# A change to a kernel

A Trainium2 kernel in raw Bass. Each change is traced through the code before it is run; then its result is given, and at the end why.

## The inputs

From the reference program:

~~~python
kernel_name = 'mk_adaln_d2_jaxref_r8_4572e6'
~~~

The reference program's inputs, by name, type and shape:

~~~text
L0_attn_x: float32 [2, 1024, 128]
L0_attn_W_r: float32 [128, 128]
L0_attn_b_r: float32 [128]
L0_attn_W_k: float32 [128, 128]
L0_attn_b_k: float32 [128]
L0_attn_W_v: float32 [128, 128]
L0_attn_b_v: float32 [128]
L0_attn_W_td: float32 [128, 128]
L0_attn_b_td: float32 [128]
L0_attn_global_decay: float32 [128]
L0_ffn_wqkv: float32 [2, 128, 1536]
L0_ffn_q_scale: float32 [2, 64]
L0_ffn_k_scale: float32 [2, 64]
L0_ffn_wo: float32 [2, 512, 128]
L0_ffn_ln_g: float32 [2, 128]
L0_ffn_ln_b: float32 [2, 128]
L0_ffn_w1: float32 [2, 128, 682]
L0_ffn_b1: float32 [2, 682]
L0_ffn_w2: float32 [2, 341, 128]
L0_ffn_b2: float32 [2, 128]
L0_c: float32 [2, 128]
L0_wmod: float32 [128, 768]
L1_attn_nu_log: float32 [64]
L1_attn_theta_log: float32 [64]
L1_attn_gamma_log: float32 [64]
L1_attn_B_re: float32 [64, 128]
L1_attn_B_im: float32 [64, 128]
L1_attn_C_re: float32 [128, 64]
L1_attn_C_im: float32 [128, 64]
L1_attn_D: float32 [128, 128]
L1_ffn_router_w: float32 [8, 128]
L1_ffn_router_bias: float32 [8]
L1_ffn_sw1: float32 [128, 256]
L1_ffn_sw3: float32 [128, 256]
L1_ffn_sw2: float32 [256, 128]
L1_ffn_ew1: float32 [8, 128, 128]
L1_ffn_ew2: float32 [8, 128, 128]
L1_c: float32 [2, 128]
L1_wmod: float32 [128, 768]
~~~

## The kernel

This version passes the check below. Parts that the changes do not touch are left out, as marked.

~~~python
from contextlib import ExitStack
import numpy as np
import concourse.bass as bass
from concourse import mybir
F32 = mybir.dt.float32
BF16 = mybir.dt.bfloat16
I32 = mybir.dt.int32
ALU = mybir.AluOpType
ACT = mybir.ActivationFunctionType
AX = mybir.AxisListType
P = 128
B, T = 2, 1024
NTOK = B * T
NT = NTOK // P
GW = 512
NG = NTOK // GW
GPB = NG // B
# ... lines 18 to 21 left out
INNER = H * DH
# ... lines 23 to 54 left out
def program(nc, a, out):
    with ExitStack() as ctx:
# ... lines 57 to 72 left out
        wlru = sb("wlru", [P, 5, P])
        wcs = sb("wcs", [P, 2, P])
        wsh = sb("wsh", [P, 2, 256])
# ... lines 76 to 78 left out
        before = sb("before", [P, NE, NE])
# ... lines 80 to 86 left out
        sc = sb("sc", [P, 16])
# ... lines 88 to 91 left out
        hsA = sb("hsA", [P, NTOK])
# ... lines 93 to 100 left out
        tcos = big[:, 5, T:]
        tsin = sb("tsin", [P, T])
# ... lines 103 to 108 left out
        hn = sb("hn", [P, 2, GW])
        sq = sb("sq", [P, 2 * INNER])
        ra = sb("ra", [P, 4 * INNER])
        rb = sb("rb", [P, 2 * INNER])
# ... lines 113 to 126 left out
        gel = sb("gel", [P, 2, GW])
        hg = sb("hg", [P, 3, GW])
# ... lines 129 to 134 left out
        psQK = ps("psQK", [P, 2, GW])
        psS = ps("psS", [P, 2, GW])
        psO = ps("psO", [P, 2, GW])
        psT0 = ps("psT0", [P, GW])
        psT1 = ps("psT1", [P, GW])
        names = """ld_x0 ld_x1 ld_x2 ld_x3 ld_wm ld_ew ld_c ld_wr ld_wa ld_wq ld_wl ld_lru ld_moe ld_out st_out
            init silu_c mod_mm mod_fin sc_ready
            ln_t1 ln_var ln_rstd ln_norm ln_t2 ln_out
# ... lines 143 to 149 left out
            bu_mm bu_half lru_g lru_m1 lru_m2 lru_a y_done xmid_ready
            rt_mm sig_done pairs_ready better_ready comb_ready sh_mm sh_act sh_h ey_done eh_mm eh_act ey_used acc_done
# ... lines 152 to 154 left out
        def gsl(g):
            return slice(g * GW, (g + 1) * GW)
        def bof(g):
            return g // GPB
        def ln_no(stage, g):
            return stage * NG + g
        def stat_bank(n):
            if n >= 4 * NG:
                bank = psS[:, 1, :] if late_kind(n) else psT0[:, :]
            elif n in (2 * NG, 3 * NG):
                bank = psQK[:, 1, :]
            else:
                bank = psS[:, 0, :] if n // NG == 1 and n % 2 else psT0[:, :]
            return bank.rearrange("p (n d) -> p n d", n=TPG)
        def stat_flat(n):
            return stat_bank(n).rearrange("p n d -> p (n d)")
        def w2_bank(l, g):
# ... lines 172 to 184 stand in the diff
            return max([k + 1 for k in range(4 * NG, n) if late_kind(k) == late_kind(n)], default=4 * NG)
        def tile(i):
            return slice(i * P, (i + 1) * P)
        LEAD = 3
        def has(i):
            return 0 <= i < NT
        def slot(h):
            return (h % 2) * 4 + h // 2
        def lows(n):
            return n // 2 + 1
        def ups(n):
            return sum(1 for m in range(n % 2, n + 1, 2) if m % NT != NT - 1)
        sg = sq[:, 0:P].rearrange("p (n e) -> p n e", n=NT)
        sel = sq[:, P:2 * P].rearrange("p (n e) -> p n e", n=NT)
        comb = sq[:, 2 * P:3 * P].rearrange("p (n e) -> p n e", n=NT)
        den = sq[:, 3 * P:3 * P + NT]
# ... lines 201 to 206 stand in the diff
            xr = a["x"].rearrange("b t d -> (b t) d").rearrange("(n p) d -> p n d", p=P)
            for g in range(NG):
                sp.dma_start(xt[:, g * TPG:(g + 1) * TPG, :], xr[:, g * TPG:(g + 1) * TPG, :]).then_inc(s[f"ld_x{g}"], 16)
            sp.dma_start(wmod[:, :, :], a["wmod"]).then_inc(s["ld_wm"], 16)
            sp.dma_start(wrkv[:, :, :], a["wrkv"]).then_inc(s["ld_wr"], 16)
            sp.dma_start(identb[:, :], a["identb"]).then_inc(s["ld_wa"], 16)
            sp.dma_start(ropeb[:, :, :, :], a["rope"]).then_inc(s["ld_wa"], 16)
            sp.dma_start(masks[:, :, :], a["masks"]).then_inc(s["ld_wa"], 16)
            sp.dma_start(qks[:, :, :, :], a["qks"].to_broadcast([P, 2, 2, DH])).then_inc(s["ld_wa"], 16)
            sp.dma_start(tvec, a["tvec"].to_broadcast([P, T])).then_inc(s["ld_lru"], 16)
            sp.dma_start(wlru[:, :, :], a["wlru"]).then_inc(s["ld_lru"], 16)
# ... lines 218 to 225 left out
            for l in range(LAYERS):
# ... lines 227 to 235 left out
                if l == 0:
                    for dst, name in ((wsh[:, :, :], "wsh"), (wsh2[:, :, :], "wsh2"), (wrt[:, :], "wrt"),
                                      (before[:, :, :], "before")):
                        sp.dma_start(dst, a[name]).then_inc(s["ld_moe"], 16)
                    sp.dma_start(rbias[:, :], a["rbias"].to_broadcast([P, NE])).then_inc(s["ld_moe"], 16)
# ... lines 241 to 246 left out
            for g in range(NG):
                sp.wait_ge(s["out_ready"], TPG * (g + 1))
                sp.dma_start(outr[:, g * TPG:(g + 1) * TPG, :], big[:, 4, gsl(g)].rearrange("p (n d) -> p n d", n=TPG)).then_inc(s["st_out"], 16)
            sp.wait_ge(s["st_out"], 16 * NG)
        @block.scalar
        def _(act):
# ... lines 253 to 256 left out
            act.activation(silc[:, :], vec[:, V_C:V_C + 4], ACT.Silu).then_inc(s["silu_c"], 1)
            def ln_norm(n, src=None):
                act.wait_ge(s["ln_rstd"], n + 1)
                if n >= 2:
                    act.wait_ge(s["ln_t2"], n - 1)
                src = stat_bank(n) if src is None else src
                for k in range(TPG):
                    act.activation(lnx[:, n % 2, k, :], src[:, k, :], ACT.Identity, bias=nmr[:, n % 2, k:k + 1],
                                   scale=rst[:, n % 2, k:k + 1]).then_inc(s["ln_norm"], 1)
            def ln_out(n, dst, scale, bias):
                act.wait_ge(s["ln_t2"], n + 1)
                act.activation(dst, out_bank(n), ACT.Identity, bias=bias, scale=scale).then_inc(s["ln_out"], 1)
            def mixer_norm(g):
                ln_norm(ln_no(0, g), xt[:, g * TPG:(g + 1) * TPG, :])
            def mixer_out(g):
                act.wait_ge(s["xT_fill"], g + 1)
                act.activation(x_cm[:, gsl(g)], psT0[:, :], ACT.Copy).then_inc(s["xT_evac"], 1)
                if g == 0:
                    act.wait_ge(s["mod_fin"], 1)
                b = bof(g)
                ln_out(ln_no(0, g), hsA[:, gsl(g)], mod[:, 0, CA, b:b + 1], mod[:, 0, SA, b:b + 1])
# ... lines 278 to 280 left out
            for g in range(NG):
                act.wait_ge(s["kv_mm"], 2 * g + 1)
                own.one(act.activation(ek[:, gsl(g)], psS[:, g % 2, :], ACT.Exp, bias=vec[:, V_BK:V_BK + 1]))
                if g == 0:
                    act.wait_ge(s["sc_ready"], 1)
                act.activation(ek[:, gsl(g)], ek[:, gsl(g)], ACT.Identity, bias=0.0, scale=sc[:, 1:2]).then_inc(s["ek_ready"], 1)
                act.wait_ge(s["ek_ready"], g + 1)
                act.activation(gek[:, gsl(g)], ek[:, gsl(g)], ACT.Identity, bias=sc[:, 3:4], scale=sc[:, 2:3]).then_inc(s["gek_ready"], 1)
# ... lines 289 to 292 left out
            for g in range(NG):
                act.wait_ge(s["r_mm"], g + 1)
                own.one(act.activation(rsg[:, gsl(g)], psQK[:, g % 2, :], ACT.Sigmoid, bias=vec[:, V_BR:V_BR + 1]))
                act.activation(rsg[:, gsl(g)], rsg[:, gsl(g)], ACT.Copy, scale=20.0).then_inc(s["r_ready"], 1)
            def squares_k(n):
# ... lines 298 to 300 left out
                act.activation(sq[:, INNER:], psQK[:, 1, :], ACT.Square).then_inc(s["sq_k"], 1)
            def squares_q(n):
# ... lines 303 to 305 left out
                act.activation(sq[:, 0:INNER], psQK[:, 0, :], ACT.Square).then_inc(s["sq_q"], 1)
            def stack_out(g):
                b = bof(g)
                ln_out(ln_no(1, g), z[:, gsl(g)], mod[:, 0, CB, b:b + 1], mod[:, 0, SB, b:b + 1])
            ln_norm(ln_no(1, 0))
            for g in range(NG):
                stack_out(g)
                if g + 1 < NG:
                    ln_norm(ln_no(1, g + 1))
# ... lines 315 to 319 left out
            def v_copy(n):
# ... lines 321 to 325 left out
                elif n == 0:
                    act.wait_ge(s["x_mixed"], NG)
                act.activation(vB[:, u, :], psO[:, 1, :], ACT.Copy).then_inc(s["v_evac"], 1)
            def p_turned(n, hb):
                act.wait_ge(s["pT_fill"], 2 * n + hb + 1)
                act.activation(pT[:, 4 * hb:4 * hb + 4, :], four((psT0, psT1)[hb]), ACT.Copy).then_inc(s["pT_evac"], 1)
            def q_turned(n):
                act.wait_ge(s["qT_fill"], n + 1)
                act.wait_ge(s["s_done"], 2 * n)
                act.activation(qT[:, :, :], four(psT0), ACT.Copy).then_inc(s["qT_evac"], 1)
            def k_turned(n):
                act.wait_ge(s["kT_fill"], n + 1)
                act.activation(kT2[:, :, n % 2::2, :], psT1[:, :].rearrange("p (c w t) -> p c w t", c=4, w=2),
                               ACT.Copy).then_inc(s["kT_evac"], 1)
            def o_turned(n):
                act.wait_ge(s["oT_fill"], n + 1)
                act.activation(oT[:, :, tile(n % NT)], four(psO[:, 0, :]), ACT.Copy).then_inc(s["oT_evac"], 1)
            def exps(n, hb):
# ... lines 344 to 346 left out
                for c in range(4):
                    k = 4 * hb + c
                    act.activation(prob[:, k, :], psS[:, hb, c * P:(c + 1) * P], ACT.Exp, bias=nmx[:, k:k + 1],
                                   accum_out=sums[:, n % 2, k:k + 1]).then_inc(s["p_ready"], 1)
            def attention(l, i):
# ... lines 352 to 355 left out
                if i == NT - 1:
                    ln_norm(ln_no(2 + l, 0))
# ... lines 358 to 369 left out
            def mlp_ln_out(l, g):
                ln_out(ln_no(2 + l, g), hn[:, g % 2, :], vec[:, V_LNG + l:V_LNG + l + 1], vec[:, V_LNB + l:V_LNB + l + 1])
            def mlp_gelus(l, g):
                for j, (o, m) in enumerate(HCH):
                    if j == 1 and g + 1 < NG:
                        ln_norm(ln_no(2 + l, g + 1))
                    elif j == 1 and l + 1 == LAYERS:
                        ln_norm(late_ln(0, 0))
# ... lines 378 to 382 left out
                    act.activation(gel[0:m, k % 2, :], psS[0:m, k % 2, :], ACT.Gelu, bias=vec[0:m, c:c + 1]).then_inc(s["gelu_done"], 1)
            for l in range(LAYERS):
# ... lines 385 to 394 left out
                if l == 0:
                    act.wait_ge(s["tabs_phase"], 1)
                    act.activation(tcos, tcos, ACT.Sin, scale=TWO_PI).then_inc(s["tabs_ready"], 1)
                    act.activation(tsin[:, :], tsin[:, :], ACT.Sin, scale=sc[:, 8:9]).then_inc(s["tabs_ready"], 1)
            def lru_out(g):
                b = bof(g)
                ln_out(late_ln(0, g), hn[:, g % 2, :], mod[:, 1, CA, b:b + 1], mod[:, 1, SA, b:b + 1])
            def expert_out(g):
                b = bof(g)
                ln_out(late_ln(1, g), hsA[:, gsl(g)], mod[:, 1, CB, b:b + 1], mod[:, 1, SB, b:b + 1])
            def shared_silu(k):
# ... lines 406 to 430 stand in the diff
                    k = g * NE + e
                    act.wait_ge(s["eh_mm"], k + 1)
                    if k >= 2:
                        act.wait_ge(s["ey_done"], NG + k - 1)
                    else:
                        act.wait_ge(s["sh_h"], 2 * NG)
                    act.activation(gel[:, k % 2, :], psQK[:, k % 2, :], ACT.Gelu).then_inc(s["eh_act"], 1)
        @block.gpsimd
        def _(pool):
# ... lines 440 to 445 left out
            def ln_rstd(n):
                pool.wait_ge(s["ln_var"], n + 1)
                if n >= 2:
                    pool.wait_ge(s["ln_norm"], TPG * (n - 1))
                own.one(pool.tensor_tensor(rst[:, n % 2, :], mv[:, n % 2, :, 1], half[:, 0:TPG], ALU.pow))
                pool.tensor_tensor(nmr[:, n % 2, :], nmean[:, n % 2, :], rst[:, n % 2, :], ALU.mult).then_inc(s["ln_rstd"], 1)
            def rope_tables(l):
                for c in range(4):
# ... lines 454 to 456 left out
                    if c % 2 == 0:
                        i = pool.tensor_tensor(dst, src, scl.unsqueeze(1).to_broadcast([P, 8, DH]), ALU.mult)
                    else:
                        r = scl.rearrange("p (a d) -> p a d", a=2)[:, ::-1, :]
                        i = pool.tensor_tensor(dst.rearrange("p n (a d) -> p n a d", a=2),
                                               src.rearrange("p n (a d) -> p n a d", a=2),
                                               r.unsqueeze(1).to_broadcast([P, 8, 2, DH // 2]), ALU.mult)
# ... lines 464 to 466 left out
            own.did(pool.tensor_tensor(sc[:, 0:1], fr[:, 0:1], vec[:, V_BTD:V_BTD + 1], ALU.pow))
            own.did(pool.tensor_tensor(sc[:, 2:3], fr[:, 0:1], vec[:, V_GD:V_GD + 1], ALU.pow))
            own.one(pool.tensor_scalar(fr[:, 1:2], vec[:, V_BTD:V_BTD + 1], 0.0, -T / 2, ALU.max, ALU.mult))
            own.one(pool.tensor_tensor(sc[:, 1:2], fr[:, 0:1], fr[:, 1:2], ALU.pow))
            pool.tensor_scalar(sc[:, 3:4], sc[:, 1:2], 1e-6, 0.0, ALU.mult, ALU.add).then_inc(s["sc_ready"], 1)
            ln_rstd(ln_no(0, 0))
            ln_rstd(ln_no(0, 1))
            for dst, src in ((4, V_NU), (5, V_TH), (6, V_GAM)):
                own.did(pool.tensor_tensor(sc[:, dst:dst + 1], fr[:, 0:1], vec[:, src:src + 1], ALU.pow))
            own.sync()
            own.one(pool.tensor_scalar(fr[:, 2:3], sc[:, 4:5], -1.0, 0.0, ALU.mult, ALU.add))
            own.one(pool.tensor_tensor(sc[:, 7:8], fr[:, 0:1], fr[:, 2:3], ALU.pow))
            for g in range(2, NG):
                ln_rstd(ln_no(0, g))
            def quotient(g):
                c = gsl(g)
                pool.wait_ge(s["rcp_ready"], g + 1)
                pool.tensor_tensor(ekv[:, c], ekv[:, c], gek[:, c], ALU.mult).then_inc(s["quot_ready"], 1)
            def current(g):
                c = gsl(g)
# ... lines 487 to 489 left out
            for g in range(NG):
                pool.wait_ge(s["gek_ready"], g + 1)
                pool.wait_ge(s["sb_ready"], g + 1)
                pool.tensor_tensor(gek[:, gsl(g)], gek[:, gsl(g)], sbb[:, gsl(g)], ALU.add).then_inc(s["den_ready"], 1)
# ... lines 494 to 498 left out
                elif g == 2:
# ... lines 500 to 508 left out
            th = sc[:, 5:6]
# ... lines 510 to 514 left out
            def phase_scalars():
                pool.wait_ge(s["ld_lru"], 32)
                ts(sc[:, 8:9], vec[:, V_SGN:V_SGN + 1], TWO_PI, 0.0, ALU.mult, ALU.add)
# ... lines 518 to 529 left out
            def phase_whole():
                ts(tcos[:, :], tvec, c(8), 0.0, ALU.mult, ALU.add)
                ts(tsin[:, :], tcos[:, :], MAGIC, -MAGIC, ALU.add, ALU.add)
            def phase_turns():
                tt(tcos[:, :], tcos[:, :], tsin[:, :], ALU.subtract)
                ts(tsin[:, :], tvec, c(9), 0.0, ALU.mult, ALU.add)
                tt(tsin[:, :], tcos[:, :], tsin[:, :], ALU.add)
            def phase_sine():
                ts(tcos[:, :], tsin[:, :], MAGIC, -MAGIC, ALU.add, ALU.add)
                tt(tsin[:, :], tsin[:, :], tcos[:, :], ALU.subtract)
                ts(tcos[:, :], tsin[:, :], 1.0, 0.25, ALU.mult, ALU.add)
            def phase_cosine():
                ts(tvec, tcos[:, :], MAGIC, -MAGIC, ALU.add, ALU.add)
                pool.tensor_tensor(tcos[:, :], tcos[:, :], tvec, ALU.subtract).then_inc(s["tabs_phase"], 1)
                ts(c(10), sc[:, 6:7], vec[:, V_SGN:V_SGN + 1], 1.0, ALU.mult, ALU.mult)
                ts(c(11), c(10), -1.0, 0.0, ALU.mult, ALU.add)
                ts(wcs[:, 0, :], wlru[:, 2, :], c(10), 0.0, ALU.mult, ALU.add)
                ts(wcs[:, 1, :], wlru[:, 3, :], c(11), 0.0, ALU.mult, ALU.add)
            for g in range(NG):
                ln_rstd(ln_no(1, g))
            def heads(x):
                return x.rearrange("p (h d) -> p h d", h=H)
            def rope_sum(n, part):
                r = slice(part * INNER, (part + 1) * INNER)
# ... lines 554 to 556 left out
                pool.tensor_tensor(o, o, rb[:, r], ALU.add).then_inc(s["sum_" + name], 1)
# ... lines 558 to 563 left out
            def k_normed(n):
# ... lines 565 to 568 left out
                pool.tensor_tensor(heads(qkn[:, INNER:]), heads(ra_k[n % 2]), rn[:, 8:16].unsqueeze(2).to_broadcast([P, H, DH]),
# ... lines 570 to 579 left out
            for l in range(LAYERS):
# ... lines 581 to 585 left out
                ln_rstd(ln_no(2 + l, 0))
                if l == 0:
                    phase_turns()
                ln_rstd(ln_no(2 + l, 1))
                if l == 0:
                    pool.wait_ge(s["rope_k"], 2 * NT)
                    pool.wait_ge(s["rope_q"], 2 * NT)
                    rope_tables(1)
                ln_rstd(ln_no(2 + l, 2))
                if l == 0:
                    phase_sine()
                ln_rstd(ln_no(2 + l, 3))
                if l == 0:
# ... lines 599 to 617 stand in the diff
        @block.vector
        def _(dve):
            own = Steps(dve, s["dve"])
            def ln_stats(n, src):
                if n >= 2:
                    dve.wait_ge(s["ln_norm"], TPG * (n - 1))
                for k in range(TPG):
                    own.did(dve.bn_stats(st6[:, k, :], src[:, k, :]))
# ... lines 626 to 639 left out
            def modulation(k):
                dve.wait_ge(s["mod_mm"], k + 1)
                own.one(dve.tensor_copy(mod[:, k, :, :], psQK[:, k, 0:12].rearrange("p (k n) -> p k n", k=6)))
# ... lines 643 to 651 left out
            def ln(n):
                dve.wait_ge(s["ln_t1"], n - NG + 1)
                ln_stats(n, stat_bank(n))
            for g in range(2, NG):
                mixer_stats(g)
            for g in range(NG):
                c = gsl(g)
                ekvp = psO[:, g % 2, :]
# ... lines 660 to 664 left out
                td = sc[:, 0:1].to_broadcast([P, GW])
                last = g * GW - 1
                first = g % GPB == 0
                dve.tensor_tensor_scan(sbb[:, c], td, ek[:, c], 0.0 if first else sbb[:, last:last + 1],
                                       ALU.mult, ALU.add).then_inc(s["sb_ready"], 1)
                own.did(dve.tensor_tensor_scan(sab[:, c], td, ekvp, 0.0 if first else sab[:, last:last + 1],
                                               ALU.mult, ALU.add))
                own.sync()
                dve.scalar_tensor_tensor(out=ekv[:, c], in0=ekvp, scalar=sc[:, 2:3], in1=sab[:, c],
# ... lines 674 to 735 left out
            def add_spikes(g):
                b, o = bof(g), (g % GPB) * GW
                own.one(dve.tensor_scalar(ekv[:, gsl(g)], ph[:, b, 1 + o:1 + o + GW], -1.0, mod[:, 0, GA, b:b + 1],
                                          ALU.is_lt, ALU.mult))
                dve.wait_ge(s["xT_evac"], g + 1)
                dve.tensor_tensor(x_cm[:, gsl(g)], x_cm[:, gsl(g)], ekv[:, gsl(g)], ALU.add).then_inc(s["x_mixed"], 1)
            add_spikes(0)
            add_spikes(1)
            ln(ln_no(1, 0))
            add_spikes(2)
            ln(ln_no(1, 1))
            add_spikes(3)
            dve.wait_ge(s["x_mixed"], NG)
            def shifted(dst, src, g, name):
                o = g * GW
                dve.tensor_copy(dst[0:64, o:o + GW], src[0:64, o:o + GW]).then_inc(s[name], 1)
                w = GW - (g % GPB == GPB - 1)
                dve.tensor_copy(dst[64:128, o + 1:o + 1 + w], src[64:128, o:o + w]).then_inc(s[name], 1)
            own.did(dve.memset(hsA[64:128, T:T + 1], 0.0))
            own.did(dve.memset(hsA[64:128, 0:1], 0.0))
# ... lines 756 to 760 left out
            def rope_products(n, part):
# ... lines 762 to 767 left out
                r = slice(part * INNER, (part + 1) * INNER)
                o = (ra_q, ra_k)[part][n % 2]
                at8 = n % (NT // B)
                dve.tensor_tensor(heads(o), heads(psQK[:, part, :]),
                                  rope[:, at8, 2 * part, :].unsqueeze(1).to_broadcast([P, H, DH]),
                                  ALU.mult).then_inc(s["rope_" + name], 1)
                dve.tensor_tensor(rb[:, r].rearrange("p (h a d) -> p h a d", h=H, a=2),
                                  psQK[:, part, :].rearrange("p (h a d) -> p h a d", h=H, a=2)[:, :, ::-1, :],
                                  rope[:, at8, 2 * part + 1, :].rearrange("p (a d) -> p a d", a=2).unsqueeze(1)
                                  .to_broadcast([P, H, 2, DH // 2]), ALU.mult).then_inc(s["rope_" + name], 1)
# ... lines 778 to 788 left out
            def q_normed(n):
# ... lines 790 to 793 left out
                dve.tensor_tensor(heads(qkn[:, 0:INNER]), heads(ra_q[n % 2]), rn[:, 0:8].unsqueeze(2).to_broadcast([P, H, DH]),
                                  ALU.mult).then_inc(s["q_ready"], 1)
            def negmax(n, hb):
                dve.wait_ge(s["s_done"], 2 * n + hb + 1)
                dve.tensor_reduce(nmx[:, 4 * hb:4 * hb + 4], psS[:, hb, :].rearrange("p (h k) -> p h k", h=4),
                                  AX.X, ALU.max, negate=True).then_inc(s["negmax"], 1)
            def o_scaled(n):
# ... lines 801 to 804 left out
                dve.tensor_tensor(osb[:, :].rearrange("p (c e d) -> p c e d", c=4, e=2),
                                  psO[:, 0, :].rearrange("p (c e d) -> p c e d", c=4, e=2),
                                  orc[:, :].rearrange("p (e c) -> p c e", e=2).unsqueeze(3).to_broadcast([P, 4, 2, DH]),
# ... lines 808 to 814 left out
            for g in range(NG):
# ... lines 816 to 818 left out
                dve.wait_ge(s["ln_out"], ln_no(1, g) + 1)
                shifted(hsA, z, g, "hsA_ready")
                if g + 2 < NG:
                    ln(ln_no(1, g + 2))
            def mid(l, g):
                n = l * NG + g
                dve.wait_ge(s["wo_done"], n + 1)
                dve.tensor_tensor(z[:, gsl(g)], z[:, gsl(g)], psQK[:, 0, :], ALU.add).then_inc(s["zmid"], 1)
                dve.wait_ge(s["zmid"], n + 1)
                shifted(hsM, z, g, "hsM_ready")
            def attention(l, i):
# ... lines 830 to 840 left out
                if i == NT - 2:
                    ln(ln_no(2 + l, 0))
# ... lines 843 to 850 left out
            for l in range(LAYERS):
                for i in range(-LEAD, NT):
                    attention(l, i)
                def gated(g, j):
# ... lines 855 to 862 left out
                    dve.scalar_tensor_tensor(out=hg[0:m, j, :], in0=psO[0:m, k % 2, :], scalar=vec[0:m, c:c + 1],
                                             in1=gel[0:m, k % 2, :], op0=ALU.add, op1=ALU.mult).then_inc(s["hg_done"], 1)
                for g in range(NG):
                    n = l * NG + g
                    if g + 1 < NG:
                        ln(ln_no(2 + l, g + 1))
                    elif l + 1 < LAYERS:
                        dve.wait_ge(s["rope_ready"], 4 * (l + 2))
                        qk_first((l + 1) * NT)
                    else:
                        ln(late_ln(0, 0))
# ... lines 874 to 878 left out
                    if g == NG - 1 and l + 1 == LAYERS:
                        ln(late_ln(0, 1))
                    dve.wait_ge(s["w2_done"], n + 1)
                    dve.scalar_tensor_tensor(out=z[:, gsl(g)], in0=w2_bank(l, g), scalar=vec[:, V_B2 + l:V_B2 + l + 1],
                                             in1=z[:, gsl(g)], op0=ALU.add, op1=ALU.add).then_inc(s["z_ready"], 1)
                    dve.wait_ge(s["z_ready"], n + 1)
                    if l + 1 < LAYERS:
                        shifted(hsA, z, g, "hsA_ready")
                    else:
                        b = bof(g)
# ... lines 889 to 921 stand in the diff
                own.did(dve.tensor_copy(osb[:, 0:2 * P], psQK[:, 1, P:3 * P]))
                own.one(dve.tensor_tensor(sel, sg, rbias[:, :].unsqueeze(1).to_broadcast([P, NT, NE]), ALU.add))
                for pairs, op in ((big4, ALU.is_equal), (big5, ALU.is_gt)):
                    dve.tensor_tensor(pairs, sel.unsqueeze(2).to_broadcast(sh4), sel.unsqueeze(3).to_broadcast(sh4),
                                      op).then_inc(s["pairs_ready"], 1)
            def weigh_experts():
                dve.wait_ge(s["better_ready"], 1)
# ... lines 929 to 934 left out
                own.did(dve.tensor_scalar(dn2, den, 1e-9, None, ALU.is_gt))
                own.one(dve.tensor_scalar(den, den, 1e-9, None, ALU.add))
                own.one(dve.reciprocal(den, den))
                own.one(dve.tensor_tensor(den, den, dn2, ALU.mult))
                own.did(dve.tensor_scalar(dn3, dn2, -0.5, 0.5, ALU.mult, ALU.add))
                own.one(dve.tensor_tensor(comb, comb, den.unsqueeze(2).to_broadcast([P, NT, NE]), ALU.mult))
                own.one(dve.tensor_tensor(sel, sel, dn3.unsqueeze(2).to_broadcast([P, NT, NE]), ALU.mult))
                dve.tensor_tensor(comb, comb, sel, ALU.add).then_inc(s["comb_ready"], 1)
# ... lines 943 to 955 stand in the diff
                dve.tensor_copy(big[:, 4, gsl(g)], psT1[:, :]).then_inc(s["ey_used"], 1)
                if g == 3:
                    weigh_experts()
            dve.wait_ge(s["ey_used"], NG)
            for g in range(NG):
                for e in range(NE):
                    k = g * NE + e
                    dve.wait_ge(s["ey_done"], NG + k + 1)
                    yb = (psS, psO)[k % 2]
# ... lines 965 to 974 left out
                own.one(dve.tensor_tensor(acc[:, g * TPG:(g + 1) * TPG, :], acc[:, g * TPG:(g + 1) * TPG, :],
                                          osb[:, bof(g) * P:(bof(g) + 1) * P].unsqueeze(1).to_broadcast([P, TPG, P]), ALU.mult))
                dve.wait_ge(s["fx_t"], g + 1)
                i = dve.tensor_tensor(big[:, 4, gsl(g)], big[:, 4, gsl(g)], (psT0, psT1)[g % 2][:, :], ALU.add)
                i.then_inc(s["out_ready"], TPG)
        @block.tensor
        def _(pe):
            mm = pe.matmul
# ... lines 983 to 986 left out
            def ln_t1(n, src):
                if n > 2 * NG:
                    pe.wait_ge(s["ln_norm"], TPG * bank_before(n))
                four(stat_flat(n), lambda k: src[:, k * P:(k + 1) * P]).then_inc(s["ln_t1"], 1)
            def ln_t2(n):
                pe.wait_ge(s["ln_norm"], TPG * (n + 1))
                if n:
                    pe.wait_ge(s["ln_out"], bank_before(n))
                four(out_bank(n), lambda k: lnx[:, n % 2, k, :]).then_inc(s["ln_t2"], 1)
            pe.wait_ge(s["ld_c"], 32)
            def mixer_turn(g):
# ... lines 998 to 1000 left out
                four(psT0, lambda k: xt[:, g * TPG + k, :]).then_inc(s["xT_fill"], 1)
            def receptance(g):
# ... lines 1003 to 1005 left out
                mm(psQK[:, g % 2, :], wrkv[:, 0, :], hsA[:, gsl(g)], start=True, stop=True).then_inc(s["r_mm"], 1)
            mixer_turn(0)
            pe.wait_ge(s["silu_c"], 1)
            def modulation(k):
                for j in range(6):
                    i = mm(psQK[:, k, j * 2:j * 2 + 2], wmod[:, k, j * P:(j + 1) * P],
# ... lines 1012 to 1015 left out
            ln_t2(ln_no(0, 0))
            pe.wait_ge(s["ld_wr"], 16)
            for g in range(NG):
                pe.wait_ge(s["ln_out"], ln_no(0, g) + 1)
                if g >= 2:
                    pe.wait_ge(s["ek_ready"], g - 1)
                mm(psS[:, g % 2, :], wrkv[:, 1, :], hsA[:, gsl(g)], start=True, stop=True).then_inc(s["kv_mm"], 1)
                if g >= 2:
                    pe.wait_ge(s["num_ready"], g - 1)
                mm(psO[:, g % 2, :], wrkv[:, 2, :], hsA[:, gsl(g)], start=True, stop=True).then_inc(s["kv_mm"], 1)
                if g + 1 < NG:
                    mixer_turn(g + 1)
                    ln_t2(ln_no(0, g + 1))
# ... lines 1029 to 1032 left out
            def proj_qk(l, i):
                n = l * NT + i
                pe.wait_ge(s["hsA_ready"], 2 * (l * NG + i // TPG + 1))
                for part in (1, 0):
# ... lines 1037 to 1040 left out
                    mm(psQK[:, part, :], hsA[:, tile(i)], wqkv[:, part * INNER:(part + 1) * INNER], start=True,
                       stop=True).then_inc(s[name + "_mm"], 1)
            def keep_clock(times, bank):
                for _ in range(times):
                    mm(bank, identb[:, :], masks[:, 1, :].unsqueeze(1).to_broadcast([P, 4, P]), start=True, stop=True)
# ... lines 1046 to 1049 left out
            keep_clock(12, psO[:, 0, :])
            for g in range(NG):
                n = ln_no(1, g)
                pe.wait_ge(s["x_mixed"], g + 1)
                if g >= 2:
                    pe.wait_ge(s["ln_norm"], TPG * (n - 1))
                four((psT0[:, :], psS[:, 0, :])[g % 2], lambda k: x_cm[:, g * GW + k * P:g * GW + (k + 1) * P]).then_inc(s["ln_t1"], 1)
# ... lines 1057 to 1060 left out
                if g:
                    ln_t2(n - 1)
            ln_t2(ln_no(1, NG - 1))
            def proj_v(l, i):
# ... lines 1065 to 1068 left out
                mm(psO[:, 1, :], hsA[:, tile(i)], wqkv[:, 2 * INNER:3 * INNER], start=True, stop=True).then_inc(s["v_fill"], 1)
            def turn_qk(l, i):
# ... lines 1071 to 1074 left out
                elif i == 1:
                    pe.wait_ge(s["kT_evac"], n)
                    pe.wait_ge(s["qT_evac"], n)
                four(psT0, lambda k: qkn[:, k * P:(k + 1) * P]).then_inc(s["qT_fill"], 1)
                pe.wait_ge(s["k_ready"], n + 1)
                four(psT1, lambda k: qkn[:, INNER + k * P:INNER + (k + 1) * P]).then_inc(s["kT_fill"], 1)
            def turn_p(l, i):
                n = l * NT + i
                for hb in range(2):
                    pe.wait_ge(s["p_ready"], 8 * n + 4 * hb + 4)
                    pe.wait_ge(s[("qT_evac", "kT_evac")[hb]], min(n + 2, (l + 1) * NT))
                    four((psT0, psT1)[hb], lambda k: prob[:, 4 * hb + k, :]).then_inc(s["pT_fill"], 1)
            def scores(l, i):
# ... lines 1088 to 1092 left out
                for e in range(2):
                    mm(psS[:, e, :], identb[:, :], masks[:, min(i % (NT // B), 1), :].unsqueeze(1).to_broadcast([P, 4, P]),
                       start=True, stop=False, skip_group_check=True)
                for c in range(4):
                    for w in range(2):
                        for e in range(2):
                            r = slice(64 * e, 64 * e + 64)
# ... lines 1100 to 1103 left out
                            j = mm(psS[64 * w:64 * w + 64, e, c * P:(c + 1) * P], qT[r, c, 64 * w:64 * w + 64], keys,
# ... lines 1105 to 1107 left out
            def weigh_v(l, i):
# ... lines 1109 to 1115 left out
                for h in range(H):
                    for w in range(2):
                        j = mm(psO[64 * w:64 * w + 64, 0, h * DH:(h + 1) * DH], pT[:, slot(h), 64 * w:64 * w + 64],
                               (vA, vB)[w][:, u, h * DH:(h + 1) * DH], start=True, stop=True)
                j.then_inc(s["pv_done"], 1)
            def turn_o(l, i):
                n = l * NT + i
                pe.wait_ge(s["o_norm"], n + 1)
                four(psO[:, 0, :], lambda k: osb[:, k * P:(k + 1) * P]).then_inc(s["oT_fill"], 1)
            def out_proj(l, g):
                if g:
                    pe.wait_ge(s["zmid"], l * NG + g)
                for c in range(4):
                    i = mm(psQK[:, 0, :], wo[:, c, :], oT[:, c, gsl(g)], start=(c == 0), stop=(c == 3))
                i.then_inc(s["wo_done"], 1)
            def turn(l, g):
                pe.wait_ge(s["hsM_ready"], 2 * (l * NG + g + 1))
                ln_t1(ln_no(2 + l, g), hsM[:, gsl(g)])
            def attention(l, i):
# ... lines 1135 to 1156 left out
                if i == NT - 1:
                    keep_clock(4, psS[:, 0, :])
                if has(i):
                    turn_o(l, i)
            def late_t1(kind, g):
                if kind == 0:
                    pe.wait_ge(s["x_mixed"], NG + g + 1)
                else:
                    pe.wait_ge(s["xmid_ready"], g + 1)
                ln_t1(late_ln(kind, g), x_cm[:, gsl(g)])
            for l in range(LAYERS):
                n = l * NT
                pe.wait_ge(s["ln_out"], ln_no(1 + l, NG - 1) + 1)
# ... lines 1170 to 1175 left out
                keep_clock(3, psS[:, 0, :])
                pe.wait_ge(s["oT_evac"], NT * (l + 1))
                ln_t2(ln_no(2 + l, 0))
                turn(l, 1)
                for g in range(NG):
# ... lines 1181 to 1186 left out
                    elif g == NG - 1:
                        late_t1(0, 0)
                    pe.wait_ge(s["ln_out"], ln_no(2 + l, g) + 1)
                    for j, (o, m) in enumerate(HCH):
# ... lines 1191 to 1194 left out
                        mm(psS[0:m, k % 2, :], w1[:, HID + o:HID + o + m], hn[:, g % 2, :], start=True,
                           stop=True).then_inc(s["g_mm"], 1)
                        mm(psO[0:m, k % 2, :], w1[:, o:o + m], hn[:, g % 2, :], start=True, stop=True).then_inc(s["a_mm"], 1)
                    if g + 2 < NG:
                        out_proj(l, g + 2)
                    if g + 1 < NG:
                        ln_t2(ln_no(2 + l, g + 1))
                    if n:
                        pe.wait_ge(s["z_ready"], n)
                    if g == NG - 2 and l + 1 < LAYERS:
                        pe.wait_ge(s["ln_norm"], TPG * (ln_no(2 + l, NG - 1) + 1))
                    if g == NG - 1 and l + 1 == LAYERS:
                        ln_t2(late_ln(0, 0))
                        late_t1(0, 1)
                    for j, (o, m) in enumerate(HCH):
                        pe.wait_ge(s["hg_done"], 3 * n + j + 1)
                        i = mm(w2_bank(l, g), w2[0:m, j, :], hg[0:m, j, :], start=(j == 0), stop=(j == 2))
# ... lines 1212 to 1216 left out
            pe.wait_ge(s["hg_done"], 3 * NG * LAYERS)
            def router(g):
                pe.wait_ge(s["ln_out"], late_ln(1, g) + 1)
                for n in range(g * TPG, (g + 1) * TPG):
                    i = mm(psQK[:, 1, n * NE:(n + 1) * NE], hsA[:, n * P:(n + 1) * P], wrt[:, :], start=True, stop=True)
                i.then_inc(s["rt_mm"], 1)
            pe.wait_ge(s["ld_moe"], 16 * 5)
            pe.wait_ge(s["z_ready"], NG * LAYERS)
# ... lines 1225 to 1273 stand in the diff
                    pe.wait_ge(s["xmid_ready"], NG)
                    expert_up(0)
                elif g:
                    shared_up(2 * g + 2)
                pe.wait_ge(s["sh_h"], 2 * g + 2)
                if g:
                    pe.wait_ge(s["ey_used"], g)
                for n in range(TPG):
# ... lines 1282 to 1287 stand in the diff
            for k in range(NG * NE):
                g, e = divmod(k, NE)
                if k + 1 < NG * NE:
                    expert_up(k + 1)
                if e == 0:
                    if g == 0:
                        pe.wait_ge(s["ey_used"], NG)
                    elif g >= 2:
                        pe.wait_ge(s["out_ready"], TPG * (g - 1))
                    four((psT0, psT1)[g % 2], lambda j: x_cm[:, g * GW + j * P:g * GW + (j + 1) * P]).then_inc(s["fx_t"], 1)
                pe.wait_ge(s["eh_act"], k + 1)
                pe.wait_ge(s["ey_used"], NG + k - 1)
                yb = (psS, psO)[k % 2]
                for n in range(TPG):
                    i = mm(yb[:, 0, n * P:(n + 1) * P], gel[:, k % 2, n * P:(n + 1) * P], ew2[:, e, :], start=True, stop=True)
                i.then_inc(s["ey_done"], 1)
# ... lines 1304 to 1326 left out
    before = np.broadcast_to((np.arange(NE)[None, :] < np.arange(NE)[:, None]).astype(np.float32), (P, NE, NE))
# ... lines 1328 to 1332 left out
def layout(i):
# ... lines 1334 to 1349 left out
    arr = {
# ... lines 1351 to 1356 left out
        "wlru": np.stack([np.concatenate([br, bi], 1), np.concatenate([bi, br], 1),
                          np.concatenate([cr, ci], 0), np.concatenate([ci, cr], 0), col("L1_attn_D").T], 1),
        "wsh": np.stack([col("L1_ffn_sw1"), col("L1_ffn_sw3")], 1),
# ... lines 1360 to 1367 left out
def kernel(**inputs):
# ... lines 1369 to 1372 left out
    args = {n: nc.dram_tensor(f"in_{n}", v.shape, mybir.dt.from_np(v.dtype), kind="ExternalInput").ap() for n, v in arrays.items()}
    out = nc.dram_tensor("out_0", (B, T, P), F32, kind="ExternalOutput").ap()
# ... lines 1375 to 1377 left out
~~~

## The check

Each version is built for the chip and then run in the instruction-level simulator with its race detector on. The run must end, and the outputs must be finite and agree with the reference within bounds. A version can fail by a data race, a semaphore race, a deadlock, NaN or inf, wrong values, a read of memory that it has not written, or a refusal by the build. The simulator fills memory that was never written with NaN and refuses most reads of bytes that still belong to an earlier tile.

## Change 1, to the kernel above

~~~diff
--- before.py
+++ after.py
@@ -172,13 +172,11 @@
             return psT0[:, :] if g >= NG - 2 and l + 1 < LAYERS else psQK[:, 1, :]
         def out_bank(n):
             return psO[:, 1, :] if n >= 4 * NG and late_kind(n) else psT1[:, :]
-        late_order = [(0, 0), (0, 1)]
-        for g in range(NG + 1):
-            late_order += [(k, h) for k, h in ((1, g - 1), (0, g + 2)) if 0 <= h < NG and (k or h > 1)]
+        late_order = [(kind, g) for kind in range(2) for g in range(NG)]
         def late_ln(kind, g):
             return 4 * NG + late_order.index((kind, g))
         def late_kind(n):
-            return late_order[n - 4 * NG][0] if n < 6 * NG - 1 else 0
+            return late_order[n - 4 * NG][0]
         def bank_before(n):
             if n < 4 * NG + 2:
                 return n
@@ -201,6 +199,11 @@
         big4 = ra[:, 0:2 * INNER].rearrange("p (n e j) -> p n e j", n=NT, e=NE)
         big5 = rb[:, :].rearrange("p (n e j) -> p n e j", n=NT, e=NE)
         sh4 = [P, NT, NE, NE]
+        lru_in = [ra[:, u * GW:(u + 1) * GW] for u in range(2)]
+        lru_half = [rb[:, u * GW:(u + 1) * GW] for u in range(2)]
+        lru_cos, lru_sin = (ra[:, u * GW:(u + 1) * GW] for u in range(2, 4))
+        def sh_banks(k):
+            return (psT0[:, :], psT1[:, :]) if k < 2 else (psS[:, k % 2, :], psO[:, k % 2, :])
         ra_q, ra_k = ([ra[:, (2 * k + u) * INNER:(2 * k + u + 1) * INNER] for u in range(2)] for k in range(2))
         @block.sync
         def _(sp):
@@ -406,25 +409,22 @@
                 act.wait_ge(s["sh_mm"], 2 * k + 1)
                 if k >= 2:
                     act.wait_ge(s["sh_h"], k - 1)
-                act.activation(gel[:, k % 2, :], psS[:, k % 2, :], ACT.Silu).then_inc(s["sh_act"], 1)
+                act.activation(gel[:, k % 2, :], sh_banks(k)[0], ACT.Silu).then_inc(s["sh_act"], 1)
             lru_out(0)
-            ln_norm(late_ln(0, 1))
-            for g in range(NG + 2):
-                if g >= 2:
-                    expert_out(g - 2)
-                if g + 1 < NG:
-                    lru_out(g + 1)
-                if g == NG:
+            for g in range(1, NG):
+                ln_norm(late_ln(0, g))
+                lru_out(g)
+            for g in range(NG):
+                ln_norm(late_ln(1, g))
+                if g == 2:
+                    shared_silu(1)
+                expert_out(g)
+                if g == 0:
                     shared_silu(0)
-                if 0 <= g - 1 < NG:
-                    ln_norm(late_ln(1, g - 1))
-                if g == NG:
-                    shared_silu(1)
-                if g + 2 < NG:
-                    ln_norm(late_ln(0, g + 2))
+            shared_silu(2)
             act.wait_ge(s["rt_mm"], NG)
             act.activation(sq[:, 0:P], psQK[:, 1, 0:P], ACT.Sigmoid).then_inc(s["sig_done"], 1)
-            for k in range(2, 2 * NG):
+            for k in range(3, 2 * NG):
                 shared_silu(k)
             for g in range(NG):
                 for e in range(NE):
@@ -599,19 +599,29 @@
                     phase_cosine()
             ln_rstd(late_ln(0, 0))
             ln_rstd(late_ln(0, 1))
-            for g in range(NG):
+            def lru_add(g):
+                pool.wait_ge(s["bu_half"], 2 * g + 2)
+                pool.tensor_tensor(lru_in[g % 2], lru_in[g % 2], lru_half[g % 2], ALU.add).then_inc(s["lru_a"], 1)
+            def lru_sine(g):
                 t = slice((g % GPB) * GW, (g % GPB + 1) * GW)
-                pool.wait_ge(s["bu_half"], 2 * g + 2)
-                pool.tensor_tensor(ra[:, 0:GW], ra[:, 0:GW], rb[:, 0:GW], ALU.add).then_inc(s["lru_a"], 1)
                 pool.wait_ge(s["lru_g"], g + 1)
                 if g:
                     pool.wait_ge(s["y_done"], g)
-                pool.tensor_tensor(hg[:, 1, :], z[:, gsl(g)], tsin[:, t], ALU.mult).then_inc(s["lru_m2"], 1)
-                if g:
-                    ln_rstd(late_ln(1, g - 1))
-                if g + 2 < NG:
-                    ln_rstd(late_ln(0, g + 2))
-            ln_rstd(late_ln(1, NG - 1))
+                pool.tensor_tensor(lru_sin, z[:, gsl(g)], tsin[:, t], ALU.mult).then_inc(s["lru_m2"], 1)
+            lru_add(0)
+            ln_rstd(late_ln(0, 2))
+            lru_sine(0)
+            lru_add(1)
+            lru_sine(1)
+            lru_add(2)
+            ln_rstd(late_ln(0, 3))
+            lru_sine(2)
+            ln_rstd(late_ln(1, 0))
+            lru_add(3)
+            ln_rstd(late_ln(1, 1))
+            lru_sine(3)
+            ln_rstd(late_ln(1, 2))
+            ln_rstd(late_ln(1, 3))
             pool.wait_ge(s["pairs_ready"], 2)
             own.one(pool.tensor_tensor(big4, big4, before[:, :, :].unsqueeze(1).to_broadcast(sh4), ALU.mult))
             pool.tensor_tensor(big4, big4, big5, ALU.add).then_inc(s["better_ready"], 1)
@@ -889,33 +899,58 @@
                         dve.scalar_tensor_tensor(out=x_cm[:, gsl(g)], in0=z[:, gsl(g)], scalar=mod[:, 0, GB, b:b + 1],
                                                  in1=x_cm[:, gsl(g)], op0=ALU.mult, op1=ALU.add).then_inc(s["x_mixed"], 1)
             dve.wait_ge(s["x_mixed"], 2 * NG)
-            for g in range(NG):
-                b = bof(g)
+            def lru_products(g):
                 t = slice((g % GPB) * GW, (g % GPB + 1) * GW)
                 dve.wait_ge(s["bu_mm"], 2 * g + 1)
                 if g == 0:
                     dve.wait_ge(s["tabs_ready"], 2)
-                else:
-                    dve.wait_ge(s["lru_g"], g)
-                dve.tensor_tensor(ra[:, 0:GW], psS[:, 0, :], tcos[:, t], ALU.mult).then_inc(s["bu_half"], 1)
+                elif g >= 2:
+                    dve.wait_ge(s["lru_g"], g - 1)
+                    dve.wait_ge(s["lru_a"], g - 1)
+                dve.tensor_tensor(lru_in[g % 2], psS[:, 0, :], tcos[:, t], ALU.mult).then_inc(s["bu_half"], 1)
                 dve.wait_ge(s["bu_mm"], 2 * g + 2)
-                dve.tensor_tensor(rb[:, 0:GW], psO[:, 0, :], tsin[:, t], ALU.mult).then_inc(s["bu_half"], 1)
-                if g:
-                    ln(late_ln(1, g - 1))
+                dve.tensor_tensor(lru_half[g % 2], psO[:, 0, :], tsin[:, t], ALU.mult).then_inc(s["bu_half"], 1)
+            def lru_scan(g):
+                t = slice((g % GPB) * GW, (g % GPB + 1) * GW)
+                last = g * GW - 1
                 dve.wait_ge(s["lru_a"], g + 1)
-                last = g * GW - 1
-                dve.tensor_tensor_scan(z[:, gsl(g)], sc[:, 7:8].to_broadcast([P, GW]), ra[:, 0:GW],
+                dve.tensor_tensor_scan(z[:, gsl(g)], sc[:, 7:8].to_broadcast([P, GW]), lru_in[g % 2],
                                        0.0 if g % GPB == 0 else z[:, last:last + 1], ALU.mult, ALU.add).then_inc(s["lru_g"], 1)
                 dve.wait_ge(s["lru_g"], g + 1)
                 if g:
                     dve.wait_ge(s["y_done"], g)
-                dve.tensor_tensor(hg[:, 0, :], z[:, gsl(g)], tcos[:, t], ALU.mult).then_inc(s["lru_m1"], 1)
-                if g + 2 < NG:
-                    ln(late_ln(0, g + 2))
+                dve.tensor_tensor(lru_cos, z[:, gsl(g)], tcos[:, t], ALU.mult).then_inc(s["lru_m1"], 1)
+            def lru_mixed(g):
+                b = bof(g)
                 dve.wait_ge(s["y_done"], g + 1)
                 dve.scalar_tensor_tensor(out=x_cm[:, gsl(g)], in0=psQK[:, 0, :], scalar=mod[:, 1, GA, b:b + 1],
                                          in1=x_cm[:, gsl(g)], op0=ALU.mult, op1=ALU.add).then_inc(s["xmid_ready"], 1)
-            ln(late_ln(1, NG - 1))
+            def shared_hidden(k):
+                g, j = divmod(k, 2)
+                dve.wait_ge(s["sh_act"], k + 1)
+                dve.wait_ge(s["sh_mm"], 2 * k + 2)
+                if g:
+                    dve.wait_ge(s["ey_done"], g)
+                dve.tensor_tensor(hg[:, j, :], sh_banks(k)[1], gel[:, k % 2, :], ALU.mult).then_inc(s["sh_h"], 1)
+            lru_products(0)
+            ln(late_ln(0, 2))
+            lru_scan(0)
+            lru_products(1)
+            lru_mixed(0)
+            lru_scan(1)
+            lru_products(2)
+            ln(late_ln(0, 3))
+            lru_mixed(1)
+            lru_scan(2)
+            ln(late_ln(1, 0))
+            lru_mixed(2)
+            lru_products(3)
+            ln(late_ln(1, 1))
+            lru_scan(3)
+            ln(late_ln(1, 2))
+            shared_hidden(0)
+            lru_mixed(3)
+            ln(late_ln(1, 3))
             def compare_scores():
                 dve.wait_ge(s["sig_done"], 1)
                 dve.wait_ge(s["gb_mm"], 2)
@@ -943,13 +978,8 @@
                 dve.wait_ge(s["comb_ready"], 1)
             acc = big[:, 4, :].rearrange("p (n d) -> p n d", n=NT)
             for g in range(NG):
-                for j in range(2):
-                    k = 2 * g + j
-                    dve.wait_ge(s["sh_act"], k + 1)
-                    dve.wait_ge(s["sh_mm"], 2 * k + 2)
-                    if g:
-                        dve.wait_ge(s["ey_done"], g)
-                    dve.tensor_tensor(hg[:, j, :], psO[:, k % 2, :], gel[:, k % 2, :], ALU.mult).then_inc(s["sh_h"], 1)
+                for k in range(max(2 * g, 1), 2 * g + 2):
+                    shared_hidden(k)
                 if g == 1:
                     compare_scores()
                 dve.wait_ge(s["ey_done"], g + 1)
@@ -1225,49 +1255,70 @@
             for b in range(B):
                 mm(psQK[:, 1, (b + 1) * P:(b + 2) * P], mod[:, 1, GB, b:b + 1].to_broadcast([P, P]), ident[:, :], start=True,
                    stop=True).then_inc(s["gb_mm"], 1)
-            for g in range(NG + 1):
-                if g < NG:
-                    pe.wait_ge(s["ln_out"], late_ln(0, g) + 1)
-                    if g:
-                        pe.wait_ge(s["bu_half"], 2 * g)
-                    mm(psS[:, 0, :], wlru[:, 0, :], hn[:, g % 2, :], start=True, stop=True).then_inc(s["bu_mm"], 1)
-                    mm(psO[:, 0, :], wlru[:, 1, :], hn[:, g % 2, :], start=True, stop=True).then_inc(s["bu_mm"], 1)
+            def lru_drive(g):
+                pe.wait_ge(s["ln_out"], late_ln(0, g) + 1)
                 if g:
-                    late_t1(1, g - 1)
-                if g < NG:
-                    mm(psQK[:, 0, :], wlru[:, 4, :], hn[:, g % 2, :], start=True, stop=False)
-                if g >= 2:
-                    ln_t2(late_ln(1, g - 2))
-                if g + 1 < NG:
-                    ln_t2(late_ln(0, g + 1))
-                if g + 2 < NG:
-                    late_t1(0, g + 2)
-                if g >= 3:
-                    router(g - 3)
-                if g < NG:
-                    pe.wait_ge(s["lru_m1"], g + 1)
-                    mm(psQK[:, 0, :], wcs[:, 0, :], hg[:, 0, :], start=False, stop=False)
-                    pe.wait_ge(s["lru_m2"], g + 1)
-                    mm(psQK[:, 0, :], wcs[:, 1, :], hg[:, 1, :], start=False, stop=True).then_inc(s["y_done"], 1)
-            router(NG - 2)
+                    pe.wait_ge(s["bu_half"], 2 * g)
+                mm(psS[:, 0, :], wlru[:, 0, :], hn[:, g % 2, :], start=True, stop=True).then_inc(s["bu_mm"], 1)
+                mm(psO[:, 0, :], wlru[:, 1, :], hn[:, g % 2, :], start=True, stop=True).then_inc(s["bu_mm"], 1)
+            def lru_direct(g):
+                if g:
+                    pe.wait_ge(s["xmid_ready"], g)
+                mm(psQK[:, 0, :], wlru[:, 4, :], hn[:, g % 2, :], start=True, stop=False)
+            def lru_back(g):
+                pe.wait_ge(s["lru_m1"], g + 1)
+                mm(psQK[:, 0, :], wcs[:, 0, :], lru_cos, start=False, stop=False)
+                pe.wait_ge(s["lru_m2"], g + 1)
+                mm(psQK[:, 0, :], wcs[:, 1, :], lru_sin, start=False, stop=True).then_inc(s["y_done"], 1)
             def shared_up(k):
                 g, j = divmod(k, 2)
-                if k >= 2:
-                    pe.wait_ge(s["sh_act"], k - 1)
-                    pe.wait_ge(s["sh_h"], k - 1)
-                mm(psS[:, k % 2, :], wsh[:, 0, j * P:(j + 1) * P], hsA[:, gsl(g)], start=True, stop=True).then_inc(s["sh_mm"], 1)
-                mm(psO[:, k % 2, :], wsh[:, 1, j * P:(j + 1) * P], hsA[:, gsl(g)], start=True, stop=True).then_inc(s["sh_mm"], 1)
+                pe.wait_ge(s["ln_out"], late_ln(1, g) + 1)
+                if k == 2:
+                    pe.wait_ge(s["bu_half"], 2 * NG)
+                elif k == 3:
+                    pe.wait_ge(s["ln_out"], late_ln(1, NG - 1) + 1)
+                elif k:
+                    pe.wait_ge(s["sh_act"], max(k - 1, 1))
+                    pe.wait_ge(s["sh_h"], max(k - 1, 1))
+                gate, up = sh_banks(k)
+                mm(gate, wsh[:, 0, j * P:(j + 1) * P], hsA[:, gsl(g)], start=True, stop=True).then_inc(s["sh_mm"], 1)
+                mm(up, wsh[:, 1, j * P:(j + 1) * P], hsA[:, gsl(g)], start=True, stop=True).then_inc(s["sh_mm"], 1)
             def expert_up(k):
                 g, e = divmod(k, NE)
                 if k >= 2:
                     pe.wait_ge(s["eh_act"], k - 1)
                 mm(psQK[:, k % 2, :], ew1[:, e, :], hsA[:, gsl(g)], start=True, stop=True).then_inc(s["eh_mm"], 1)
-            pe.wait_ge(s["bu_half"], 2 * NG)
+            lru_drive(0)
+            lru_direct(0)
+            ln_t2(late_ln(0, 1))
+            late_t1(0, 2)
+            lru_drive(1)
+            lru_back(0)
+            ln_t2(late_ln(0, 2))
+            late_t1(0, 3)
+            late_t1(1, 0)
+            lru_direct(1)
+            lru_drive(2)
+            lru_back(1)
+            late_t1(1, 1)
+            lru_direct(2)
+            ln_t2(late_ln(0, 3))
+            lru_back(2)
+            lru_drive(3)
+            late_t1(1, 2)
+            lru_direct(3)
+            ln_t2(late_ln(1, 0))
             shared_up(0)
+            lru_back(3)
+            ln_t2(late_ln(1, 1))
+            late_t1(1, 3)
+            router(0)
             shared_up(1)
-            ln_t2(late_ln(1, NG - 1))
+            ln_t2(late_ln(1, 2))
+            router(1)
             shared_up(2)
-            router(NG - 1)
+            ln_t2(late_ln(1, 3))
+            router(2)
             pe.wait_ge(s["ld_ew"], 32)
             for g in range(NG):
                 if g == NG - 1:
@@ -1282,6 +1333,8 @@
                     for j in range(2):
                         i = mm(psT1[:, n * P:(n + 1) * P], hg[:, j, n * P:(n + 1) * P], wsh2[:, j, :], start=(j == 0), stop=(j == 1))
                 i.then_inc(s["ey_done"], 1)
+                if g == 0:
+                    router(NG - 1)
                 if g + 1 < NG:
                     shared_up(2 * g + 3)
             pe.wait_ge(s["pairs_ready"], 1)
~~~

### Trace

1. The diff, hunk by hunk.
 - Hunk 1: `late_order` becomes all of kind 0 and then all of kind 1; `late_kind` loses its special case for the last index. Affects `stat_bank`, `out_bank`, `bank_before`.
 - Hunk 2: new views `lru_in`, `lru_half`, `lru_cos`, `lru_sin` in `ra`/`rb`; `sh_banks` gives psT0/psT1 for k < 2, otherwise psS/psO.
 - Hunk 3 (scalar): late order of `ln_norm`, `lru_out`, `expert_out`, `shared_silu`.
 - Hunk 4 (gpsimd): `lru_add`, `lru_sine` and `ln_rstd` unrolled by hand; semaphores lru_a, lru_m2, ln_rstd.
 - Hunk 5 (vector): `lru_products`, `lru_scan`, `lru_mixed`, `shared_hidden` unrolled.
 - Hunk 6 (vector): the loop over shared halves starts at k = 1 for g = 0.
 - Hunk 7 (tensor): drive, direct, back, late_t1, ln_t2, shared_up and router unrolled.
 - Hunk 8 (tensor): router(3) and later shared_up calls in the g loop.

2. Numbers for hunk 1. NG = NTOK/GW = 4, TPG is 4 tiles per group (`TPG * (g + 1)` and GW/P agree). late_ln(0,g) = 16, 17, 18, 19 and late_ln(1,g) = 20, 21, 22, 23. `late_kind(23)` indexes entry 7, in range. `bank_before(n)` returns n for n < 18; beyond that it is the last earlier index of the same kind plus one, default 16. So bank_before(18) = 18, (19) = 19, (20) = 16, (21) = 21, (22) = 22, (23) = 23. Kind 0 uses psT0/psT1, kind 1 uses psS[:,1]/psO[:,1].

3. Is the LN numbering in one order on every engine? Vector `ln` runs 18, 19, 20, 21, 22, 23 after 16 and 17; gpsimd `ln_rstd` the same; scalar `ln_norm` 17 through 23; tensor ln_t1 and ln_t2 each ascending. Counted waits therefore mean what their numbers say.

4. Hunk 2 space. `rb` is `[P, 2 * INNER]` and `ra` is `[P, 4 * INNER]`. INNER is one bank of 512 columns, since `psQK[:, part, :]` holds a part of INNER. Two lru_half slots and four ra slots of 512 fit exactly. lru_cos and lru_sin lie at columns 1024 to 2047, apart from lru_in.

5. Tensor queue, first trip. `lru_drive(0)` waits ln_out >= 17 and writes psS0, psO0. `lru_direct(0)` opens psQK0. `ln_t2(17)` waits ln_norm >= 72 and ln_out >= 17; scalar does lru_out(0) (ln_out 17), then ln_norm(17), which needs only ln_rstd and ln_t2 >= 16. That opens. `late_t1(0,2)` = ln_t1(18) waits ln_norm >= 72: met.

6. `lru_drive(1)` waits ln_out >= 18: scalar's lru_out(1) needs ln_t2 >= 18, done by ln_t2(17). It also waits bu_half >= 2, from lru_products(0) on vector, so psS0 and psO0 have been read before the rewrite. `lru_back(0)` waits lru_m1 >= 1 and lru_m2 >= 1. Vector's order products(0), ln(18), scan(0) reaches lru_m1; gpsimd's lru_add(0), ln_rstd(18), lru_sine(0) reaches lru_m2. y_done becomes 1.

7. `ln_t2(18)` waits ln_norm >= 76 and ln_out >= 18. Scalar's ln_norm(18) follows lru_out(1) and needs ln_t2 >= 17. Met. `late_t1(0,3)` = ln_t1(19) waits ln_norm >= 76: met. `late_t1(1,0)` = ln_t1(20) waits xmid_ready >= 1 and ln_norm >= 64. Vector reaches lru_mixed(0) after lru_products(1), fed by lru_drive(1). Met.

8. `lru_direct(1)` waits xmid_ready >= 1, so psQK0 has been read. `lru_drive(2)` waits ln_out >= 19, from scalar's lru_out(2) after ln_t2(18), and bu_half >= 4. Could hn[0] be overwritten while lru_direct(0) still reads it? lru_out(2) waits ln_t2 >= 19, raised by a matmul after lru_direct(0), and the Trainium skill's TensorE page says MATMULs complete in program order. Closed. `lru_back(1)` needs scan(1) and lru_sine(1); neither asks for anything beyond lru_a >= 2, lru_g >= 2 and y_done >= 1. Met.

9. Next on the tensor queue is `late_t1(1, 1)` = ln_t1(21). Its waits: `xmid_ready` >= 2, reached because vector passes products(2) and ln(19) (ln_t1(19) is done) to lru_mixed(1); and `pe.wait_ge(s["ln_norm"], TPG * bank_before(n))` = 4 * 21 = 84. Who raises ln_norm from 80 to 84? Indices 0 to 19 account for 80, so 84 requires all four activations of ln_norm(20).

10. Where does scalar stand? Its queue is
 `for g in range(1, NG): ln_norm(late_ln(0, g)); lru_out(g)`, and only then the loop with `ln_norm(late_ln(1, g))`. After lru_out(2) it runs ln_norm(19): ln_rstd(19) on gpsimd follows lru_add(2), which needs bu_half >= 6, given by products(2). ln_norm reaches 80. Then lru_out(3) calls `ln_out(19)`, with `act.wait_ge(s["ln_t2"], n + 1)` = 20.

11. Who brings ln_t2 to 20? Calls 0 to 18 have made it 19. The twentieth is `ln_t2(late_ln(0, 3))` on the tensor engine, which in the new text stands after `late_t1(1, 1)` and `lru_direct(2)`. So tensor waits for ln_norm 84 before it issues ln_t2(19), while scalar waits for ln_t2(19) before it issues ln_norm(20).

12. Can anything break the ring? ln_norm is raised in the printed text only inside scalar's `ln_norm`, and ln_t2 only inside the tensor engine's `ln_t2`. Waits sit in each engine's in-order instruction stream; the only reorder that the skill grants TensorE is the pull-ahead of LDWEIGHTS, not of a matmul past a wait. The lines between `if n < 4 * NG + 2` and `return max(...)` are contiguous by the hunk's line numbers, so 84 is exact. The old order interleaved kinds, so its numbers differ; they do not help here.

13. The other engines then drain: vector stops in lru_scan(2) or soon after, at latest at lru_mixed(2) waiting y_done >= 3; gpsimd stops likewise. Nothing they still do raises ln_norm or ln_t2.

14. Remaining places, briefly. `shared_up(0)` writes psT0/psT1 after ln_out >= 21, which implies that kind 0's statistics and outputs were read. lru_products(2) rewrites slot 0 after lru_g >= 1 and lru_a >= 1, so its readers are done. lru_sine(1) rewrites lru_sin after y_done >= 1. No race shows up before the stop.

15. Weighing: the cycle ln_t1(21) → ln_norm(20) → lru_out(3) → ln_t2(19) → ln_t1(21) holds on every schedule, and the accesses traced before it are ordered. The forecast is a hang with the tensor engine at `late_t1(1, 1)` and the scalar engine at `lru_out(3)`.

Verdict before the run: it deadlocks (chance of passing: 3 in 100).

### Result

The version deadlocked.

~~~text
DeadlockException: Deadlock detected!
simulate(): machine quiescent with 20 timeline(s) still parked — deadlock:
  Core 0: PE waits for ACT, ACT waits for PE.
  The program has branches, so an instruction said to be still to come may never run.
  Core 0: PE is stuck at I-8219 (Matmult, kernel.py:1015): ln_norm (Sem123) is 80 and must be >= 84. ACT I-1522 (Activation, kernel.py:267) would add 1, but comes 2 instructions after I-1519, where ACT is stuck; 15 more instructions would add to it.
  Core 0: ACT is stuck at I-1519 (Activation, kernel.py:271): ln_t2 (Sem124) is 19 and must b
~~~

## Trying a fix

Steps 9 to 12 found this ring: ln_norm 80 of 84 on PE, ln_t2 19 on ACT. `late_t1(1, 1)` must follow `ln_t2(late_ln(0, 3))`. `late_t1(1, 2)` repeats the slip: ln_norm 88 follows `expert_out(0)` and `shared_silu(0)`, so it must follow `ln_t2(late_ln(1, 0))` and `shared_up(0)`.

~~~diff
--- before.py
+++ after.py
@@ -1301,13 +1301,13 @@
             lru_drive(2)
             lru_back(1)
-            late_t1(1, 1)
             lru_direct(2)
             ln_t2(late_ln(0, 3))
+            late_t1(1, 1)
             lru_back(2)
             lru_drive(3)
-            late_t1(1, 2)
             lru_direct(3)
             ln_t2(late_ln(1, 0))
             shared_up(0)
+            late_t1(1, 2)
             lru_back(3)
             ln_t2(late_ln(1, 1))
~~~

`ln_t2(19)` now frees `lru_out(3)`, so index 20 is normalized before `late_t1(1, 1)`. `ln_t2(20)` and `shared_up(0)` free ACT for index 21 before `late_t1(1, 2)`; neither turn needs the `lru_back` behind it. `late_t1(1, 3)` already follows its suppliers. No bank or count changes, and each LN sequence stays ascending. The remaining risk is a race in the shared or router part, which the hang had hidden. Chance of passing: 88 in 100.

The patched version passed the check.

The run confirms that the patched version ends with matching outputs; it was not run on a chip. The patch cures the fault: every unrolled call stays, and the two turns give up only a place where they could not complete. The second ring, at `late_t1(1, 2)`, rests on the printed lines alone, since no run tested either move by itself. No further place to mend shows in the printed order.

## Why change 1 failed

The kernel code decides this: an engine runs its waits in program order, so no increment that a wait counts may depend on an instruction queued behind that wait.

The kernel before the change also put `late_t1(1, 1)` ahead of `ln_t2(late_ln(0, 3))`. There the interleaved order made `late_ln(1, 0)` 19, so the wait was for 80, and scalar ran that norm before `lru_out(3)`.

A chip would hang too (not run): the Trainium skill's TensorE page lets only LDWEIGHTS be pulled ahead, and its page on debugging hangs names unsatisfiable semaphore waits as a cause.

The trace in hindsight. The forecast was right; steps 9 to 11 decided it and hold. The one increment that the message names on ACT and the 15 further ones are the 16 activations of norms 20 to 23. Step 13 left the other stops open. By recount vector passes `lru_scan(2)` and `ln(late_ln(1, 0))` and parks at `lru_mixed(2)`, which wants `y_done` 3; gpsimd parks at `lru_add(3)`, which wants `bu_half` 8. The result settles the doubt in step 12 about whether anything else raises the two counts. The trace stopped at the first ring and so did not reach the one at `late_t1(1, 2)`, which the patch mends as well; the patched version passed with both turns moved.

To carry over. When a change renumbers calls behind counting semaphores and reorders them by hand on several engines, recompute each counted wait. Then check that every increment it needs can be issued without an instruction queued behind that wait, and go on past the first ring to the end of the queue.
